# A change to a kernel

A Trainium2 kernel in raw Bass. Each change is traced through the code before it is run; then its result is given, and at the end why.

## The inputs

From the reference program:

~~~python
kernel_name = 'mk_flamingo_gated_d2_seqx_r4_5016f5'
~~~

The reference program's inputs, by name, type and shape:

~~~text
x: float32 [8, 256, 512]
ctx_2048: float32 [8, 256, 512]
g_xattn: float32 [2]
g_ffn: float32 [2]
L0_xattn_Wh: float32 [4, 128, 128]
L0_xattn_wg_w: float32 [512, 512]
L0_xattn_wo_w: float32 [512, 512]
L0_xattn_gn_gamma: float32 [512]
L0_xattn_gn_beta: float32 [512]
L0_ffn_W_up: float32 [512, 512]
L0_ffn_W_down: float32 [512, 512]
L0_ffn_W_gate: float32 [8, 512]
L0_ffn_W_expert: float32 [512, 512]
L1_ffn_w_gate: float32 [512, 64]
L1_ffn_w_shared_up: float32 [512, 256]
L1_ffn_w_shared_down: float32 [128, 512]
L1_ffn_w_up: float32 [64, 512, 128]
L1_ffn_w_down: float32 [64, 64, 512]
~~~

## The kernel

This version passes the check below. Parts that the changes do not touch are left out, as marked.

~~~python
from contextlib import ExitStack
import numpy as np
import concourse.bass as bass
from concourse import mybir
F32 = mybir.dt.float32
BF16 = mybir.dt.bfloat16
U32 = mybir.dt.uint32
ALU = mybir.AluOpType
ACT = mybir.ActivationFunctionType
AX = mybir.AxisListType
P = 128
NB, S, D = 8, 256, 512
T = S // P
# ... lines 14 to 21 left out
E1, HE, TOPK, CAP = 64, 64, 6, 256
HT = CAP // P
HC = 2 * HT
# ... lines 25 to 31 stand in the diff
XW = D + 2 * TAG
def decay_mask():
# ... lines 34 to 40 left out
def build(nc, io, out):
# ... lines 42 to 48 left out
    with ExitStack() as outer:
        def sem(name):
            return outer.enter_context(nc.semaphore(name))
        def sb(name, shape, dt=F32, ctx=outer):
            return ctx.enter_context(nc.sbuf_tensor(name, shape, dt))
        ident = sb("ident", [P, P])
        ident16 = sb("ident16", [P, P], BF16)
        ones32 = sb("ones32", [P, HD])
# ... lines 57 to 67 stand in the diff
            wo = sb("wo", [P, KC, D], ctx=mid)
            wupT = sb("wupT", [P, KC, D], ctx=mid)
# ... lines 70 to 75 left out
            gamma = sb("gamma", [P, KC], ctx=mid)
            beta = sb("beta", [P, KC], ctx=mid)
# ... lines 78 to 84 stand in the diff
                         nrT_d=nrT_d, w_in=[sem(f"w_in{u}") for u in range(4)],
                         gate_in=sem("gate_in"), wo_in=sem("wo_in"), ffn_in=sem("ffn_in"), route_in=sem("route_in"))
            start = nc.sbuf_base
            sb("arena", [P, 124 * 256], ctx=mid)
            put = lambda n, shape, kb, d=F32: nc.alloc_sbuf_tensor_at(n, shape, d, offset=start + int(1024 * kb))
            banks = mid.enter_context(nc.psum_tensor("banks", [P, 2 * KC, D], F32))
# ... lines 91 to 128 left out
def hold(eng, s, n, passed):
    eng.wait_ge(s, n)
# ... lines 131 to 137 stand in the diff
    put, banks = v["put"], v["banks"]
    mask = put("mask", [P, T, H0, S], 0)
    cT = [put(f"a_cT{u}", [P, KC, S], 8 + 4 * u) for u in range(2)]
# ... lines 141 to 149 left out
    gates = sb("gates", [P, 4])
# ... lines 151 to 164 left out
    xT_mm, xT_ok, q_mm, q_ok, v_mm, v_ok, s_mm = (sem("a_" + n) for n in "xT_mm xT_ok q_mm q_ok v_mm v_ok s_mm".split())
    stored = [sem(f"a_stored{u}") for u in range(2)]
    sc_chain, at_done, passed = sem("a_sc_chain"), sem("a_at_done"), sem("a_passed")
    consts_ok = sem("consts_ok")
    v.update(a_done=at_done, a_stored=stored, a_q_mm=q_mm, a_tanh=tg_done, a_consts=consts_ok, a_const=pool_c, a_v_ok=v_ok)
    def sync(sp):
# ... lines 171 to 205 left out
        last = NB // 2 - 1
# ... lines 207 to 209 left out
    def gpsimd(pool):
# ... lines 211 to 214 left out
        g.memset(ones32[:, :], 1.0).then_inc(consts_ok, 1)
# ... lines 216 to 224 stand in the diff
                            pattern=[[-1, P]], channel_multiplier=1).then_inc(pool_c, 1)
        g.affine_select(out=before16[:, :], in_=before16[:, :], compare_op=ALU.is_gt, fill=0.0, base=0,
                        pattern=[[1, P]], channel_multiplier=-1).then_inc(pool_c, 1)
        with pool.Fori(0, NB // 2) as i:
            for u in range(2):
                pool.wait_ge(var_ok, at(i, u))
                g.tensor_tensor(rstd[:, :], veps[:, :], mhalf[:, :], ALU.pow).then_inc(rstd_ok, 1)
    def scalar(act):
# ... lines 233 to 235 left out
        A = nc.scalar.activation
# ... lines 237 to 261 left out
    def vector(dve):
        n = [0]
        def link(ins, sem_, base):
            n[0] += 1
            ins.then_inc(sem_, 1)
            hold(dve, sem_, base + n[0], passed)
        nc.vector.memset(zeros[:, :], 0.0).then_inc(zero_set, 1)
        PER = 3
# ... lines 270 to 298 left out
        for j, part in enumerate(computed):
            dve.wait_ge(sc_chain, 2 + j)
            nc.vector.scalar_tensor_tensor(out=part(mask), in0=part(AT), scalar=-1.0, in1=part(AT), op0=ALU.mult, op1=ALU.max).then_inc(at_done, 1)
        for j, part in enumerate(computed):
# ... lines 303 to 305 left out
    def tensor(pe):
        mm = nc.tensor.matmul
# ... lines 308 to 324 left out
        def values(i, u):
# ... lines 326 to 329 left out
            for t in range(T):
                for h in range(H0):
                    last = mm(pY[:, t * D + h * P:t * D + (h + 1) * P], cT[u][:, h, t * P:(t + 1) * P], wh[:, h, :], start=True, stop=True)
            last.then_inc(v_mm, 1)
        def queries(i, u):
            pe.wait_ge(xT_ok, at(i, u))
            for h in range(H0):
                last = mm(pX[:, h * S:(h + 1) * S], gram[:, h, :], xnT[u][:, h, :], start=True, stop=True)
            last.then_inc(q_mm, 1)
        def scores(i, u):
            for h in range(H0):
                mm(pS[h // 2][:, (h % 2) * S:(h % 2 + 1) * S], cT[u][:, h, 0:P], qT[:, h, :], start=False, stop=False, skip_group_check=True)
                last = mm(pS[2][:, h * P:(h + 1) * P], cT[u][:, h, P:S], qT[:, h, P:S], start=False, stop=False, skip_group_check=True)
# ... lines 343 to 361 left out
        for k in range(3):
            last = mm(pS[k][:, :], zeros[:, 0:P], zeros[:, :], start=False, stop=True, skip_group_check=True)
        last.then_inc(s_mm, 1)
    return dict(sync=sync, gpsimd=gpsimd, scalar=scalar, vector=vector, tensor=tensor)
# ... lines 366 to 389 stand in the diff
LB = NB - 1
RELEASES = {
    "F.out0": ("n_ok", 2, 1), "F.out1": ("n_ok", 2, 2), "F.turnA": ("yT_ok", 2, 1), "F.turnB": ("yT_ok", 2, 2),
    "F.gateA": ("zT_ok", 2, 1), "F.gateB": ("zT_ok", 2, 2), "F.x1a": ("x1_ok", 2, 1), "F.x1b": ("x1_ok", 2, 2),
    "F.turn2A": ("x2T_ok", 2, 1), "F.turn2B": ("x2T_ok", 2, 2), "F.logits": ("gap_ok", 1, 1),
# ... lines 395 to 403 stand in the diff
def schedule():
# ... lines 405 to 437 left out
def main_loop(nc, io, outer, mid, v):
# ... lines 439 to 447 stand in the diff
    probs = [put(f"t_probs{k}", [P, G, D], 8 * k) for k in range(NP)]
    key = [put(f"b_key{u}", [P, T, D], 32 + 4 * u) for u in range(2)]
    qry = [put(f"b_qry{u}", [P, T, D], 40 + 4 * u) for u in range(2)]
# ... lines 451 to 456 left out
    xin = put("b_x", [P, T, D], 89)
    norm = put("f_norm", [P, T, D], 93)
    normT = put("f_normT", [P, KC, S], 97)
# ... lines 460 to 466 stand in the diff
    xT = [put(f"e_xT{u}", [P, 2, KC, CAP], 65 + 8 * u) for u in range(2)]
    e_acc = put("e_acc", [P, NT, D], 81)
    diag = [put(f"e_diag{u}", [P, TOPK // 2, P], 113 + 1.5 * u) for u in range(2)]
# ... lines 470 to 480 left out
    mrow = two("t_mrow", [P, D], BF16)
# ... lines 482 to 502 stand in the diff
    work = [banks[:, G + k, :] for k in range(NW)]
    pV = banks[:, G + NW, :]
    def bank(name, b):
        return work[WORK[name, b][0]]
    halves = lambda t: t[:, :].rearrange("p (k s) -> p k s", k=2)
    W = {}
    for name in (
            "o_mm", "nT_mm", "gate_mm", "x1_mm", "x2T_mm", "lg_mm", "up_mm", "ex_mm", "dn_mm",
            "s_mm", "mT_mm", "st_mm", "pv_mm", "z_mm",
            "x4T_mm", "gt_mm", "su_mm", "pos_mm",
            "f_chain", "t_chain", "r_chain",
# ... lines 514 to 524 stand in the diff
        sp.dma_start(xnT[:, :, :], xnT_d[b, :, :].rearrange("p (k s) -> p k s", k=KC)).then_inc(W["xnT_in"], 16)
        sp.dma_start(xin[:, :, :], io["x"][b, :, :].rearrange("(t p) d -> p t d", p=P)).then_inc(W["x_in"], 16)
    v["load_front"] = load_front
    def sync(sp):
# ... lines 529 to 549 left out
        def r_keep(b):
            sp.wait_ge(W["x4T_ok"], 2 * b + 2)
# ... lines 552 to 562 left out
    def gpsimd(pool):
# ... lines 564 to 569 stand in the diff
                g_.tensor_tensor(rstdF[:, :], vepsF[:, :], mhalf[:, :], ALU.pow).then_inc(W["f_rstd_ok"], 1)
            return stage
        def r_rsqrt(b):
            pool.wait_ge(W["r_var"], b + 1)
            g_.tensor_tensor(rstdR[:, :], vepsR[:, :], mhalf[:, :], ALU.pow).then_inc(W["r_rstd_ok"], 1)
        def last_rsqrt(t):
            def stage(b):
                pool.wait_ge(W["r_var"], last(b, t))
                g_.tensor_tensor(rstdR[:, t:t + 1], vepsR[:, t:t + 1], mhalf[:, t:t + 1], ALU.pow).then_inc(W["r_rstd_ok"], 1)
# ... lines 579 to 596 left out
        def add(g):
            def stage(b):
                pool.wait_ge(W["att_ok"], 2 * b + g + 1)
                since(pool, W[f"accst{b % 2}"], 16 * (b // 2))
                g_.tensor_tensor(acc[b % 2][:, g, :], xs[b % 2][:, g, :], att[:, :], ALU.add).then_inc(W["x3_ok"], 1)
# ... lines 602 to 616 left out
        def last_rows(t):
            def stage(b):
                pool.wait_ge(W["route_ok"], last(b, t))
                for k in range(TOPK):
                    send_row(b, t, k)
            return stage
        steps({"R.stats": r_rsqrt, "F.stats": f_rsqrt(1), "F.stats2": f_rsqrt(2), "F.stats3": f_rsqrt(3),
               "T.add0": add(0), "T.add1": add(1), "T.sum0a": sum_up(0, 1), "T.sum0b": sum_up(0, 2), "T.sum0c": sum_up(0, 3),
               "T.sum1a": sum_up(1, 1), "T.sum1b": sum_up(1, 2), "T.sum1c": sum_up(1, 3),
               "R.x0": send_rows(0), "R.x1": send_rows(1), "R.x2": send_rows(2), "R.x3": send_rows(3),
               "L.add0": add(0), "L.add1": add(1), "L.stats0": last_rsqrt(0), "L.stats1": last_rsqrt(1),
# ... lines 628 to 634 stand in the diff
                    act.wait_ge(v["gate_in"], 16 * 3)
                act.wait_ge(W["nT_mm"], 2 * b + half + 1)
                p = halves(bank(f"F.turn{'AB'[half]}", b))
# ... lines 638 to 640 left out
                done.then_inc(W["yT_ok"], 1)
            return stage
        def f_turn2(half):
            def stage(b):
                act.wait_ge(W["x2T_mm"], 2 * b + half + 1)
                A(normT[:, 2 * half:2 * half + 2, :], halves(bank(f"F.turn2{'AB'[half]}", b)), ACT.Copy).then_inc(W["x2T_ok"], 1)
            return stage
        def f_best(b):
            act.wait_ge(W["gap_ok"], b + 1)
            A(egap[:, :, :], gap[:, :, :], ACT.Exp).then_inc(W["egap_ok"], 1)
        def f_up(half):
            def stage(b):
                act.wait_ge(W["up_mm"], 2 * b + half + 1)
                A(hT[:, 2 * half:2 * half + 2, :], halves(bank(f"F.up{'AB'[half]}", b)), ACT.Relu).then_inc(W["uT_ok"], 1)
            return stage
        def rows_of(g):
            def stage(b):
                act.wait_ge(W["mT_mm"], 2 * b + g + 1)
                A(mrow[g][:, :], bank(f"{'TL'[b == LB]}.M{g}", b)[:, :].bitcast(BF16)[:, 0:D], ACT.Copy).then_inc(W["mrow_ok"], 1)
# ... lines 660 to 670 left out
        def last_exps(n):
            def stage(b):
# ... lines 673 to 678 left out
                A(probs[n % NP][:, :, :], quad[:, :, :], ACT.Exp, scale=SCALE1).then_inc(W["exp_ok"], 1)
            return stage
        def keep(g):
            def stage(b):
                act.wait_ge(W["pv_mm"], 8 * b + 4 * g + 4)
                since(act, W["x3_ok"], 2 * b + g)
                A(att[:, :], pV[:, :], ACT.Copy).then_inc(W["kept_ok"], 1)
            return stage
        def r_turn(half):
            def stage(b):
                act.wait_ge(W["x4T_mm"], 2 * b + half + 1)
# ... lines 690 to 708 stand in the diff
            act.dma_start(rows[p * n:(p + 1) * n, :].rearrange("(q r) d -> q r d", r=HC),
                          zero[:, 0:rows.shape[1]].unsqueeze(1).broadcast_to([P, HC, rows.shape[1]])).then_inc(W[done], 16)
        fills = [(xs_d, p, "xs_zero") for p in range(PAIRS)] + [(y_d, p, "y_zero") for p in range(NB * S * TOPK // (P * HC))]
        def clearing(stage, when):
# ... lines 713 to 715 left out
                    clear(*fills.pop(0))
# ... lines 717 to 727 stand in the diff
        for name in ("F.turnA", "F.turnB", "F.turn2A", "F.turn2B", "F.best", "F.upA", "F.upB"):
# ... lines 729 to 731 left out
        def shared_raw(c):
            def stage(b):
                act.wait_ge(W["su_mm"], c + 1)
                A(raw[c], bank(f"L.up{c}", b)[:, :], ACT.Copy).then_inc(W["raw_ok"], 1)
# ... lines 736 to 740 left out
    def vector(dve):
# ... lines 742 to 748 stand in the diff
            ins.then_inc(s, 1)
            dve.wait_ge(s, done[stream])
        def moments(stream, st, mv, veps, ok):
# ... lines 752 to 754 left out
            V.tensor_scalar(veps[:, :], mv[:, :, 1], (GN_EPS if ok == "f_var1" else LN_EPS), None, ALU.add).then_inc(W[ok[:5]], 1)
# ... lines 756 to 767 left out
            def stage(b):
                dve.wait_ge(W["yT_ok"], 2 * b + half + 1)
                dve.wait_ge(W["gate_mm"], 2 * b + half + 1)
                V.scalar_tensor_tensor(out=zT[:, 2 * half:2 * half + 2, :], in0=halves(quad[:, G - 1 - half, :] if b == 0 else bank(f"F.gate{'AB'[half]}", b)), scalar=0.0,
                                       in1=hT[:, 2 * half:2 * half + 2, :], op0=ALU.max, op1=ALU.mult).then_inc(W["zT_ok"], 1)
            return stage
        def f_res1(t):
            def stage(b):
                dve.wait_ge(W["x1_mm"], 2 * b + t + 1)
                if t == 0:
                    dve.wait_ge(W["x_in"], 16 * (b + 1))
                V.scalar_tensor_tensor(out=xs[b % 2][:, t, :], in0=bank(f"F.x1{'ab'[t]}", b)[:, :], scalar=tg_x[:, 0:1],
                                       in1=xin[:, t, :], op0=ALU.mult, op1=ALU.add).then_inc(W["x1_ok"], 1)
# ... lines 781 to 808 left out
            def stage(b):
                x = xs[b % 2]
                dve.wait_ge(W["ex_mm"], 2 * b + t + 1)
                V.scalar_tensor_tensor(out=x[:, t, :], in0=bank(f"F.expert{t}", b)[:, :], scalar=rw[:, 2, t:t + 1],
                                       in1=x[:, t, :], op0=ALU.mult, op1=ALU.add).then_inc(W["e_ok"], 1)
            return stage
        def f_down(t):
            def stage(b):
                x = xs[b % 2]
                dve.wait_ge(W["dn_mm"], 2 * b + t + 1)
                dve.wait_ge(W["e_ok"], 2 * b + t + 1)
                V.scalar_tensor_tensor(out=x[:, t, :], in0=bank(f"F.down{t}", b)[:, :], scalar=tg_f[:, 0:1], in1=x[:, t, :],
                                       op0=ALU.mult, op1=ALU.add).then_inc(W["x2_ok"], 1)
# ... lines 822 to 835 left out
            def stage(b):
                dve.wait_ge(W["s_mm"], 8 * b + n + 1)
                if m == 0:
                    since(dve, W["nmp_ok"], 2 * b + g - 1)
                V.tensor_reduce(nmx[g][:, m, :], quad[:, :, :], axis=AX.X, op=ALU.max, negate=True).then_inc(W["mx_ok"], 1)
# ... lines 841 to 852 left out
        def attended(g):
            def stage(b):
# ... lines 855 to 865 left out
                dve.wait_ge(W["kept_ok"], 2 * b + g + 1)
                V.scalar_tensor_tensor(out=att[:, :], in0=att[:, :], scalar=tg_x[:, 1:2], in1=rsum,
                                       op0=ALU.mult, op1=ALU.mult).then_inc(W["att_ok"], 1)
            return stage
        def r_stats(b):
# ... lines 871 to 875 left out
        def last_stats(t):
            def stage(b):
                dve.wait_ge(W["x3_ok"], 2 * b + t + 1)
                link("r", V.bn_stats(stR[:, t, :], acc[b % 2][:, t, :]))
# ... lines 880 to 885 stand in the diff
                if t == 0:
                    dve.wait_ge(W[f"xscat{b % 2}"], 16 * T * TOPK * (b // 2))
# ... lines 888 to 893 stand in the diff
            since(dve, W[f"xscat{b % 2}"], 16 * T * TOPK * (b // 2))
            since(dve, W["x4T_mm"], 2 * b)
# ... lines 896 to 972 stand in the diff
            stages[f"F.x1{'ab'[t]}"] = f_res1(t)
            stages[f"F.expert{t}"] = f_expert(t)
# ... lines 975 to 984 stand in the diff
    def tensor(pe):
        mm, tr = nc.tensor.matmul, nc.tensor.transpose
# ... lines 987 to 1011 left out
        def f_out(s):
            def stage(b):
                if s == 0:
# ... lines 1015 to 1021 stand in the diff
                    for t in range(T):
                        ins = mm(dst[:, h * P:(h + 1) * P], AT[:, t, h, s * P:(s + 1) * P],
# ... lines 1024 to 1026 left out
        def f_turn(half):
            def stage(b):
                pe.wait_ge(W["n_ok"], 2 * b + 2)
                transposes(open_bank(f"F.turn{'AB'[half]}", b), norm, half).then_inc(W["nT_mm"], 1)
            return stage
        def f_gate(half):
            def stage(b):
                if half == 0:
                    pe.wait_ge(W["xnT_in"], 16 * (b + 1))
                by_features(open_bank(f"F.gate{'AB'[half]}", b), wg, xnT, half).then_inc(W["gate_mm"], 1)
# ... lines 1037 to 1044 left out
            def stage(b):
                if b == 0:
                    pe.wait_ge(v["wo_in"], 16)
                pe.wait_ge(W["zT_ok"], 2 * b + 2)
                by_rows(open_bank(f"F.x1{'ab'[t]}", b)[:, :], zT, wo, t).then_inc(W["x1_mm"], 1)
            return stage
        def f_turn2(half):
            def stage(b):
                pe.wait_ge(W["x2n_ok"], b + 1)
                transposes(open_bank(f"F.turn2{'AB'[half]}", b), norm, half).then_inc(W["x2T_mm"], 1)
# ... lines 1055 to 1064 left out
            def stage(b):
                pe.wait_ge(W["x2T_ok"], 2 * b + 2)
                if b == 0:
                    pe.wait_ge(v["ffn_in"], 16 * 4)
                by_features(open_bank(f"F.up{'AB'[half]}", b), wupT, normT, half).then_inc(W["up_mm"], 1)
            return stage
        def f_expert(t):
            def stage(b):
                pe.wait_ge(W["x2T_ok"], 2 * b + 2)
                by_rows(open_bank(f"F.expert{t}", b)[:, :], normT, wexp, t).then_inc(W["ex_mm"], 1)
            return stage
        def f_down(t):
            def stage(b):
                pe.wait_ge(W["uT_ok"], 2 * b + 2)
                by_rows(open_bank(f"F.down{t}", b)[:, :], hT, wdnT, t).then_inc(W["dn_mm"], 1)
# ... lines 1080 to 1109 left out
            def stage(b):
                pe.wait_ge(W["nmp_ok"], 2 * b + g + 1)
                dst = open_bank(f"{'TL'[b == LB]}.M{g}", b)[:, :].bitcast(BF16)
                for m in range(KC):
                    ins = tr(dst[:, m * P:(m + 1) * P], nmp[:, m, :, :].rearrange("p h k -> p (h k)"), ident16[:, :])
                ins.then_inc(W["mT_mm"], 1)
# ... lines 1116 to 1144 left out
            def stage(b):
                dst = open_bank(f"T.Z{g}", b)
                pe.wait_ge(W["sum_ok"], 3 * (2 * b + g) + 3)
                for q in range(G):
                    ins = mm(dst[q * HD:(q + 1) * HD, :], ones32[:, :], psum0[:, q, :], start=True, stop=True)
                ins.then_inc(W["z_mm"], 1)
            return stage
        def r_turn(half):
            def stage(b):
                pe.wait_ge(W["x4n_ok"], b + 1)
                if b == 0:
                    pe.wait_ge(v["route_in"], 16 * 3)
                transposes(open_bank(f"R.turn{'AB'[half]}", b), normR[b % 2], half).then_inc(W["x4T_mm"], 1)
            return stage
        def r_gates(b):
            pe.wait_ge(W["x4T_ok"], 2 * b + 2)
            dst = open_bank("R.gates", b)
            for t in range(T):
                ins = by_rows(dst[:, t * E1:(t + 1) * E1], normRT, wg1, t)
            ins.then_inc(W["gt_mm"], 1)
        def last_turn(t):
            def stage(b):
                pe.wait_ge(W["x4n_ok"], last(b, t))
                dst = open_bank(f"L.turn{t}", b)
# ... lines 1169 to 1172 left out
        def last_gates(t):
            def stage(b):
                pe.wait_ge(W["x4T_ok"], 2 * b + t + 1)
                by_rows(open_bank(f"L.gates{t}", b)[:, 0:E1], normRT, wg1, t).then_inc(W["gt_mm"], 1)
            return stage
        def last_pos(t):
            def stage(b):
# ... lines 1180 to 1186 stand in the diff
                if c == 0:
# ... lines 1188 to 1190 left out
                if c == LB:
                    pe.wait_ge(W["x4T_ok"], 2 * b + 2)
                by_features(open_bank(f"L.up{c}", b), wsu, normRT if c == LB else nrT[c], 0).then_inc(W["su_mm"], 1)
            return stage
        def r_pos(b):
            pe.wait_ge(W["m_ok"], b + 1)
# ... lines 1197 to 1203 stand in the diff
        for t in range(T):
# ... lines 1205 to 1225 left out
    v.update(W=W, quad=quad, work=work, pV=pV, xg=xg, eo=eo, xT=xT, e_acc=e_acc, diag=diag, shT=shT, raw=raw)
    return dict(sync=sync, gpsimd=gpsimd, scalar=scalar, vector=vector, tensor=tensor)
def experts(nc, io, out, outer, mid, v):
    XB, OB = 4, 4
    HC = HT * 2
    HALF = TOPK // 2
    sem = lambda n: outer.enter_context(nc.semaphore(n))
    sb = lambda n, s, d=F32: mid.enter_context(nc.sbuf_tensor(n, s, d))
    ident, comb_all = v["ident"], v["comb_all"]
# ... lines 1235 to 1241 left out
    W, xg, eo, xT, acc, diag, shT, wsd, raw, tg_f = (v[n] for n in "W xg eo xT e_acc diag shT wsd raw tg_f".split())
# ... lines 1243 to 1298 left out
        g_ = nc.gpsimd
# ... lines 1300 to 1311 left out
        A = nc.scalar.activation
# ... lines 1313 to 1360 left out
        V = nc.vector
# ... lines 1362 to 1429 left out
    def tensor(pe):
        mm, tr = nc.tensor.matmul, nc.tensor.transpose
        def transpose(p, e):
# ... lines 1433 to 1435 left out
            for t in range(HT):
                since(pe, (xA_ok, xB_ok)[t], 2 * p + e)
                for k in range(KC):
                    last = tr(pT[t][:, k * P:(k + 1) * P], xg[u][:, HT * e + t, k * P:(k + 1) * P], ident[:, :])
                last.then_inc(T_mm, 1)
        def up(p, j):
# ... lines 1442 to 1449 left out
            for k in range(KC):
                for e in range(2):
                    last = mm(pU[j][HE * e:HE * (e + 1), 0:CAP], wu[u][:, e, k, j * HE:(j + 1) * HE],
                              xT[p % 3][:, e, k, :], start=(k == 0), stop=(k == KC - 1))
            last.then_inc((gate_mm, up_mm)[j], 1)
        def down(p, t):
# ... lines 1456 to 1460 left out
            for e in range(2):
                last = mm(pD[2 * t + e][:, :], hT[p % 2][HE * e:HE * (e + 1), t * P:(t + 1) * P], wd[u][HE * e:HE * (e + 1), :],
                          start=True, stop=True)
# ... lines 1464 to 1470 stand in the diff
            for e in range(2):
                transpose(p, e)
        pe.wait_ge(W["kept_ok"], 2 * NB)
# ... lines 1474 to 1482 left out
        def halves(i):
# ... lines 1484 to 1494 left out
            for k in range(HALF):
                last = mm(pD[i % HC][:, :], diag[i % 2][:, k, :], parts[u][:, k, :], start=False, stop=(k == HALF - 1))
# ... lines 1497 to 1516 left out
        "gates": c(np.concatenate([np.tile(a(g_xattn)[None, :], (P, 1)), np.tile(a(g_ffn)[None, :], (P, 1))], axis=1)),
# ... lines 1518 to 1540 left out
~~~

## The check

Each version is built for the chip and then run in the instruction-level simulator with its race detector on. The run must end, and the outputs must be finite and agree with the reference within bounds. A version can fail by a data race, a semaphore race, a deadlock, NaN or inf, wrong values, a read of memory that it has not written, or a refusal by the build. The simulator fills memory that was never written with NaN and refuses most reads of bytes that still belong to an earlier tile.

## Change 1, to the kernel above

~~~diff
--- before.py
+++ after.py
@@ -25,7 +25,7 @@
 SH = 128
 GN_EPS, LN_EPS = 1e-3, 1e-5
 SCALE1 = float(1.0 / np.sqrt(np.float32(HD)))
-SKIP = 1.0e6
+ROWS_END = 1 << 15
 NOWHERE = 1 << 20
 PAIRS = E1 // 2
 TAG = 8
@@ -57,11 +57,10 @@
         ones16 = sb("ones16", [P, P], BF16)
         before16 = sb("before16", [P, P], BF16)
         mhalf = sb("mhalf", [P, T])
-        iota_e = sb("iota_e", [P, E1])
-        tok_f = sb("tok_f", [P, 1])
+        iota_e = sb("iota_e", [P, E1 + TAG])
+        place_e = sb("place_e", [P, E1])
         tg_x = sb("tg_x", [P, 2])
         tg_f = sb("tg_f", [P, 2])
-        iota_k = sb("iota_k", [P, TAG])
         comb_all = sb("comb_all", [P, NT, TOPK])
         with ExitStack() as mid:
             wg = sb("wg", [P, KC, D], ctx=mid)
@@ -78,7 +77,7 @@
             AT = sb("AT", [P, T, H0, S], ctx=mid)
             zero = sb("zero", [P, XW], ctx=mid)
             constants = dict(ident=ident, ident16=ident16, ones32=ones32, ones16=ones16, before16=before16, mhalf=mhalf,
-                             iota_e=iota_e, tok_f=tok_f, tg_x=tg_x, tg_f=tg_f, comb_all=comb_all, iota_k=iota_k)
+                             iota_e=iota_e, place_e=place_e, tg_x=tg_x, tg_f=tg_f, comb_all=comb_all)
             weights = dict(wg=wg, wo=wo, wupT=wupT, wdnT=wdnT, wexp=wexp, wg0=wg0, wg1=wg1, wsu=wsu, wsd=wsd,
                            gamma=gamma, beta=beta, AT=AT, zero=zero)
             drams = dict(xnT_d=xnT_d, v_d=v_d, xs_d=xs_d, y_d=y_d, acc_d=acc_d,
@@ -131,7 +130,7 @@
     eng.sem_inc(passed, 1)
 def setup_and_scores(nc, io, outer, mid, v):
     ident, ident16, ones32, ones16, before16 = (v[n] for n in "ident ident16 ones32 ones16 before16".split())
-    mhalf, iota_e, tok_f, tg_x, tg_f, AT = (v[n] for n in "mhalf iota_e tok_f tg_x tg_f AT".split())
+    mhalf, iota_e, place_e, tg_x, tg_f, AT = (v[n] for n in "mhalf iota_e place_e tg_x tg_f AT".split())
     xnT_d, v_d = (v[n] for n in "xnT_d v_d".split())
     sem = lambda n: outer.enter_context(nc.semaphore(n))
     sb = lambda n, s, d=F32: mid.enter_context(nc.sbuf_tensor(n, s, d))
@@ -216,9 +215,8 @@
         g.memset(ones16[:, :], 1.0).then_inc(consts_ok, 1)
         g.memset(v["zero"][:, :], 0.0).then_inc(consts_ok, 1)
         g.memset(mhalf[:, :], -0.5).then_inc(pool_c, 1)
-        g.iota(iota_e[:, :], pattern=[[1, E1]], base=0, channel_multiplier=0, allow_small_or_imprecise_dtypes=True).then_inc(consts_ok, 1)
-        g.iota(tok_f[:, :], pattern=[[0, 1]], base=0, channel_multiplier=TOPK, allow_small_or_imprecise_dtypes=True).then_inc(consts_ok, 1)
-        g.iota(v["iota_k"][:, :], pattern=[[1, TAG]], base=-NOWHERE, channel_multiplier=0, allow_small_or_imprecise_dtypes=True).then_inc(consts_ok, 1)
+        g.iota(iota_e[:, :], pattern=[[1, E1 + TAG]], base=0, channel_multiplier=0, allow_small_or_imprecise_dtypes=True).then_inc(consts_ok, 1)
+        g.iota(place_e[:, :], pattern=[[-CAP, E1]], base=ROWS_END, channel_multiplier=0, allow_small_or_imprecise_dtypes=True).then_inc(consts_ok, 1)
         pool.wait_ge(pool_c, 4)
         for m in (ident, ident16):
             g.affine_select(out=m[:, :], in_=m[:, :], compare_op=ALU.not_equal, fill=1.0, base=0,
@@ -366,24 +364,24 @@
 ORDER = [(u.split("+")[0], int(u.split("+")[1])) for u in """
 F.out0+0 T.sum1a+2 T.Q7+2 F.stats+0 F.out1+0 T.V4+2 T.sum1b+2 T.S0+1 T.V5+2 F.norm+0 T.cT+1 T.S1+1 F.gateA+0 T.sum1c+2 F.turnA+0 T.S2+1
 T.A1+2 T.add0+2 T.V6+2 T.V7+2 T.Z1+2 F.turnB+0 F.gateB+0 T.S3+1 T.P0+1 T.add1+2 R.acc+2 R.x0+3 R.stats+2 F.x1a+0 T.S4+1 R.x1+3 T.M0+1
-R.norm+2 F.x1b+0 T.Q0+1 R.turnA+2 F.stats2+0 R.turnB+2 R.keep+2 F.next+0 R.x2+3 T.Q1+1 T.sum0a+1 R.gates+2 F.turn2A+0 F.norm2+0 F.turn2B+0
-T.S5+1 R.x3+3 T.V0+1 F.logits+0 T.V1+1 F.best+0 T.S6+1 F.upA+0 R.sigmoid+2 T.S7+1 T.P1+1 F.upB+0 R.hot+2 T.Q2+1 F.weight+0 T.M1+1
-F.expert0+0 F.keys+0 T.Q3+1 F.expert1+0 R.pos+2 R.slots+2 R.places+2 T.Q4+1 T.sum0b+1 T.sum0c+1 F.down0+0 T.Q5+1 F.down1+0 T.V2+1 T.Q6+1
+R.norm+2 F.x1b+0 T.Q0+1 R.turnA+2 F.stats2+0 R.turnB+2 R.keep+2 F.next+0 R.x2+3 T.Q1+1 T.sum0a+1 R.gates+2 F.turn2A+0 F.norm2+0 F.turn2B+0 R.top+2
+T.S5+1 R.x3+3 T.V0+1 F.logits+0 T.V1+1 F.best+0 T.S6+1 F.upA+0 T.S7+1 T.P1+1 F.upB+0 T.Q2+1 F.weight+0 T.M1+1
+F.expert0+0 F.keys+0 T.Q3+1 F.expert1+0 R.pos+2 R.slots+2 R.weigh+2 T.Q4+1 T.sum0b+1 T.sum0c+1 F.down0+0 T.Q5+1 F.down1+0 T.V2+1 T.Q6+1
 F.stats3+0 F.norm3+0 T.A0+1 T.Z0+1 T.V3+1
 """.split()]
 STEPS = 7
 ENDING = [(u.split("/")[0], int(u.split("/")[1])) for u in """
 T.sum1a/5 T.Q7/5 F.out0/7 T.S0/6 F.out1/7 T.V4/5 T.sum1b/5 F.stats/7 T.S1/6 T.V5/5 T.cT/6 F.norm/7 T.S2/6 T.sum1c/5 T.A1/5 T.add0/5 T.V6/5
 F.turnA/7 T.V7/5 T.Z1/5 F.turnB/7 T.add1/5 T.S3/6 F.gateA/7 R.x0/4 R.stats/5 F.gateB/7 R.x1/4 T.S4/6 T.P0/6 F.keys/7 R.acc/5 F.x1a/7
-R.norm/5 T.S5/6 T.M0/6 F.x1b/7 R.turnA/5 R.turnB/5 F.stats2/7 F.next/7 R.x2/4 T.Q0/6 F.norm2/7 R.gates/5 T.S6/6 F.turn2A/7 F.turn2B/7 T.V0/6
-R.x3/4 T.sum0a/6 F.logits/7 T.S7/6 R.sigmoid/5 T.sum0b/6 T.P1/6 F.upA/7 T.Q1/6 T.sum0c/6 F.upB/7 F.best/7 T.Q2/6 R.hot/5 F.weight/7 T.M1/6
-F.expert0/7 R.slots/5 R.places/5 R.x0/5 R.pos/5 T.Q3/6 T.V1/6 F.down0/7 R.keep/5 T.Q4/6 F.expert1/7 T.Q5/6 R.x1/5 F.down1/7 T.V2/6 L.load/7
+R.norm/5 T.S5/6 T.M0/6 F.x1b/7 R.turnA/5 R.turnB/5 F.stats2/7 F.next/7 R.x2/4 T.Q0/6 F.norm2/7 R.gates/5 T.S6/6 R.top/5 F.turn2A/7 F.turn2B/7 T.V0/6
+R.x3/4 T.sum0a/6 F.logits/7 T.S7/6 T.sum0b/6 T.P1/6 F.upA/7 T.Q1/6 T.sum0c/6 F.upB/7 F.best/7 T.Q2/6 F.weight/7 T.M1/6
+F.expert0/7 R.slots/5 R.weigh/5 R.x0/5 R.pos/5 T.Q3/6 T.V1/6 F.down0/7 R.keep/5 T.Q4/6 F.expert1/7 T.Q5/6 R.x1/5 F.down1/7 T.V2/6 L.load/7
 T.Q6/6 F.stats3/7 T.V3/6 T.Z0/6 F.norm3/7 R.x2/5 T.Q7/6 T.V4/6 T.cT/7 R.acc/6 T.A0/6 R.x3/5 L.S0/7 T.sum1a/6 T.V5/6 T.V6/6 L.S1/7 T.add0/6
 L.S2/7 L.S3/7 T.sum1b/6 L.up0/7 L.S4/7 T.V7/6 L.P0/7 T.sum1c/6 L.S5/7 T.A1/6 L.M0/7 T.add1/6 T.Z1/6 L.Q0/7 R.stats/6 R.x0/6 L.Q1/7 R.norm/6
-L.S6/7 R.turnA/6 R.turnB/6 L.S7/7 L.P1/7 R.gates/6 L.Q2/7 L.M1/7 R.sigmoid/6 L.add0/7 R.hot/6 L.V0/7 L.Q3/7 R.slots/6 L.V1/7 R.x1/6 L.Q4/7
-R.pos/6 R.places/6 L.A0/7 L.V2/7 L.Q5/7 L.V3/7 L.Q6/7 L.stats0/7 R.x2/6 L.V4/7 L.Q7/7 L.V5/7 L.norm0/7 L.V6/7 L.add1/7 L.V7/7 L.turn0/7
-L.gates0/7 L.up1/7 L.A1/7 L.sigmoid0/7 L.stats1/7 L.pos0/7 R.keep/6 L.hot0/7 L.turn1/7 L.gates1/7 L.up2/7 L.norm1/7 L.pos1/7 L.slots0/7
-R.x3/6 L.up3/7 L.places0/7 L.up4/7 L.sigmoid1/7 L.hot1/7 L.rows0/7 L.slots1/7 L.up5/7 L.rows1/7 L.up6/7 L.places1/7 L.up7/7
+L.S6/7 R.turnA/6 R.turnB/6 L.S7/7 L.P1/7 R.gates/6 L.Q2/7 L.M1/7 R.top/6 L.add0/7 L.V0/7 L.Q3/7 R.slots/6 L.V1/7 L.stats0/7 R.x1/6 L.Q4/7
+R.pos/6 R.weigh/6 L.A0/7 L.V2/7 L.Q5/7 L.V3/7 L.Q6/7 R.x2/6 L.V4/7 L.Q7/7 L.V5/7 L.norm0/7 L.V6/7 L.add1/7 L.V7/7 L.turn0/7
+L.gates0/7 L.up1/7 L.A1/7 L.top0/7 L.stats1/7 L.pos0/7 R.keep/6 L.turn1/7 L.gates1/7 L.up2/7 L.slots0/7 L.norm1/7 L.pos1/7
+R.x3/6 L.up3/7 L.top1/7 L.up4/7 L.rows0/7 L.slots1/7 L.weigh0/7 L.up5/7 L.rows1/7 L.up6/7 L.weigh1/7 L.up7/7
 """.split()]
 NW = 3
 NP = 4
@@ -395,9 +393,9 @@
     "F.upA": ("uT_ok", 2, 1), "F.upB": ("uT_ok", 2, 2), "F.expert0": ("e_ok", 2, 1), "F.expert1": ("e_ok", 2, 2),
     "F.down0": ("x2_ok", 2, 1), "F.down1": ("x2_ok", 2, 2),
     "T.M0": ("mrow_ok", 2, 1), "T.M1": ("mrow_ok", 2, 2), "T.Z0": ("sums_ok", 2, 1), "T.Z1": ("sums_ok", 2, 2),
-    "R.turnA": ("x4T_ok", 2, 1), "R.turnB": ("x4T_ok", 2, 2), "R.gates": ("eg_ok", 1, 1), "R.pos": ("pos_ok", 1, 1),
+    "R.turnA": ("x4T_ok", 2, 1), "R.turnB": ("x4T_ok", 2, 2), "R.gates": ("top_ok", 1, 1), "R.pos": ("pos_ok", 1, 1),
     "L.M0": ("mrow_ok", 2, 1), "L.M1": ("mrow_ok", 2, 2), "L.V0": ("sums_ok", 2, 1), "L.V4": ("sums_ok", 2, 2),
-    "L.turn0": ("x4T_ok", 2, 1), "L.turn1": ("x4T_ok", 2, 2), "L.gates0": ("eg_ok", 1, 1), "L.gates1": ("eg_ok", 1, 2),
+    "L.turn0": ("x4T_ok", 2, 1), "L.turn1": ("x4T_ok", 2, 2), "L.gates0": ("top_ok", 1, 1), "L.gates1": ("top_ok", 1, 2),
     "L.pos0": ("pos_ok", 1, 1), "L.pos1": ("pos_ok", 1, 2),
 } | {f"L.up{c}": ("raw_ok", 0, c + 1) for c in range(NB)}
 QUADS = {f"{p}.{u}{n}": (s, n + 1) for u, s in (("S", "mx_ok"), ("Q", "exp_ok")) for n in range(8) for p in "TL"}
@@ -439,9 +437,9 @@
     sem = lambda n: outer.enter_context(nc.semaphore(n))
     sb = lambda n, s, d=F32: mid.enter_context(nc.sbuf_tensor(n, s, d))
     ident, ident16, ones32, ones16, before16 = (v[n] for n in "ident ident16 ones32 ones16 before16".split())
-    mhalf, iota_e, tok_f, tg_x, tg_f, AT = (v[n] for n in "mhalf iota_e tok_f tg_x tg_f AT".split())
+    mhalf, iota_e, place_e, tg_x, tg_f, AT = (v[n] for n in "mhalf iota_e place_e tg_x tg_f AT".split())
     wg, wo, wupT, wdnT, wexp, wg0, wg1, wsu, wsd = (v[n] for n in "wg wo wupT wdnT wexp wg0 wg1 wsu wsd".split())
-    gamma, beta, comb_all, iota_k, zero = (v[n] for n in "gamma beta comb_all iota_k zero".split())
+    gamma, beta, comb_all, zero = (v[n] for n in "gamma beta comb_all zero".split())
     xnT_d, v_d, xs_d, y_d, acc_d, nrT_d, w_in = (v[n] for n in "xnT_d v_d xs_d y_d acc_d nrT_d w_in".split())
     two = lambda name, shape, dt=F32: [sb(f"{name}{u}", shape, dt) for u in range(2)]
     put, banks, at_done, stored, consts_ok = (v[n] for n in "put banks a_done a_stored a_consts".split())
@@ -460,7 +458,7 @@
     hT = put("f_hT", [P, KC, S], 101)
     zT = put("f_zT", [P, KC, S], 105)
     cT = put("b_cT", [P, KC, S], 109)
-    ohp = put("r_ohp", [P, T, TOPK, E1], 113)
+    rsum = put("t_rsum", [P, D], 113)[:, :]
     nrT = [put(f"r_nrT{b}", [P, KC, S], 81 + 4 * b) for b in range(LB)]
     xg = [put(f"e_xg{u}", [P, HC, XW], 8.25 * u) for u in range(4)]
     eo = [put(f"e_eo{u}", [P, HC, D], 33 + 8 * u) for u in range(4)]
@@ -482,21 +480,20 @@
     normRT = sb("r_normT", [P, KC, S])
     raw = [t[:, 0:2, :].rearrange("p k s -> p (k s)") for t in nrT + [normRT]]
     stR, mvR, vepsR, rstdR = sb("r_st", [P, T, 6]), sb("r_mv", [P, T, 2]), sb("r_veps", [P, T]), sb("r_rstd", [P, T])
-    eg = sb("r_eg", [P, T, E1])
-    score = sb("r_score", [P, T, E1])
     top = sb("r_top", [P, T, 8])
     topi = sb("r_topi", [P, T, 8], U32)
     topf = [normR[u][:, :, D:D + TAG] for u in range(2)]
     tokk = [normR[u][:, :, D + TAG:XW] for u in range(2)]
-    onehot = sb("r_onehot", [P, T, TOPK, E1], BF16)
-    chosen = sb("r_chosen", [P, T, E1])
+    marked = sb("r_marked", [P, T, E1 + TAG])
     chosen16 = sb("r_chosen16", [P, T, E1], BF16)
     cum = sb("r_cum", [P, E1])
-    cum16 = sb("r_cum16", [P, T, E1], BF16)
-    post = sb("r_post", [P, T, E1])
-    rsum = ohp[:, :, :, :].rearrange("p t k e -> p (t k e)")[:, 0:D]
-    pos = sb("r_pos", [P, T, TOPK])
-    small = sb("r_small", [P, 4, T, TOPK])
+    cum16 = sb("r_cum16", [P, E1], BF16)
+    room = sb("r_room", [P, T, E1])
+    left = sb("r_left", [P, T, E1])
+    slot = sb("r_slot", [P, T, E1])
+    slot8 = sb("r_slot8", [P, T, 8])
+    etop = sb("r_etop", [P, T, 8])
+    sig = sb("r_sig", [P, T, 8])
     wsum = sb("r_wsum", [P, 2, T])
     xaddr = two("r_xaddr", [P, T, TOPK], U32)
     quad = banks[:, 0:G, :]
@@ -514,11 +511,13 @@
             "f_var", "f_rstd_ok", "n_ok", "zT_ok", "x1_ok", "x2n_ok", "gap_ok", "e_ok", "x2_ok", "q_ok",
             "mx_ok", "nmp_ok", "sum_ok", "sums_ok", "att_ok", "x3_ok",
             "r_var", "r_rstd_ok", "x4n_ok", "m_ok", "pos_ok", "route_ok", "shT_ok",
-            "yT_ok", "x2T_ok", "uT_ok", "egap_ok", "mrow_ok", "exp_ok", "kept_ok", "x4T_ok", "eg_ok", "raw_ok", "es_ok",
+            "yT_ok", "x2T_ok", "uT_ok", "egap_ok", "mrow_ok", "exp_ok", "kept_ok", "x4T_ok", "top_ok", "etop_ok", "raw_ok", "es_ok",
             "zero_ok",
             "nr_kept", "nr_in", "nr_last", "x_in", "xnT_in", "val_in", "cT_in", "key_in0", "key_in1", "accst0", "accst1", "xscat0", "xscat1", "xs_zero", "y_zero"):
         W[name] = sem("b_" + name)
     last = lambda b, t: b + 1 + t
+    def tiles(b, t):
+        return (range(T), slice(0, T), b + 1) if t is None else ((t,), slice(t, t + 1), last(b, t))
     def load_front(sp, b):
         sp.wait_ge(stored[b % 2], 2 * 16 * (b // 2 + 1))
         sp.dma_start(val[:, :, :], v_d[b, :, :].rearrange("p (t d) -> p t d", t=T)).then_inc(W["val_in"], 16)
@@ -564,6 +563,12 @@
         g_ = nc.gpsimd
         g_.memset(nmp[:, :, :, :], 0.0).then_inc(W["zero_ok"], 1)
         g_.memset(cum[:, :], 0.0).then_inc(W["zero_ok"], 1)
+        pool.wait_ge(at_done, 4)
+        for u in range(2):
+            g_.iota(tokk[u], pattern=[[TOPK * P, T], [1, TAG]], base=u * TOPK * S - NOWHERE, channel_multiplier=TOPK,
+                    allow_small_or_imprecise_dtypes=True).then_inc(W["zero_ok"], 1)
+            g_.iota(topf[u][:, :, TOPK:TAG], pattern=[[0, T], [1, TAG - TOPK]], base=E1, channel_multiplier=0,
+                    allow_small_or_imprecise_dtypes=True).then_inc(W["zero_ok"], 1)
         def f_rsqrt(k):
             def stage(b):
                 pool.wait_ge(W["f_var"], 3 * b + k)
@@ -628,7 +633,7 @@
                "L.rows0": last_rows(0), "L.rows1": last_rows(1)})
     def scalar(act):
         A = nc.scalar.activation
-        act.wait_ge(consts_ok, 6)
+        act.wait_ge(consts_ok, 5)
         def f_affine(half):
             def stage(b):
                 if b == 0:
@@ -690,19 +695,17 @@
                 since(act, W["nr_kept"], 16 * b)
                 A(normRT[:, 2 * half:2 * half + 2, :], halves(bank(f"R.turn{'AB'[half]}", b)), ACT.Copy).then_inc(W["x4T_ok"], 1)
             return stage
-        def r_gates(b):
-            act.wait_ge(W["gt_mm"], b + 1)
-            A(eg[:, :, :], bank("R.gates", b)[:, 0:T * E1].rearrange("p (t e) -> p t e", t=T), ACT.Exp, scale=-1.0).then_inc(W["eg_ok"], 1)
+        def r_exps(part):
+            def stage(b):
+                each, ts, n = tiles(b, part)
+                act.wait_ge(W["top_ok"], n)
+                A(etop[:, ts, :], top[:, ts, :], ACT.Exp, scale=-1.0).then_inc(W["etop_ok"], 1)
+            return stage
         def last_turn(t):
             def stage(b):
                 act.wait_ge(W["x4T_mm"], 2 * b + t + 1)
                 act.wait_ge(W["nr_kept"], 16 * b)
                 A(normRT[:, :, t * P:(t + 1) * P], bank(f"L.turn{t}", b)[:, :].rearrange("p (k s) -> p k s", k=KC), ACT.Copy).then_inc(W["x4T_ok"], 1)
-            return stage
-        def last_gates(t):
-            def stage(b):
-                act.wait_ge(W["gt_mm"], last(b, t))
-                A(eg[:, t, :], bank(f"L.gates{t}", b)[:, 0:E1], ACT.Exp, scale=-1.0).then_inc(W["eg_ok"], 1)
             return stage
         def clear(rows, p, done):
             n = P * HC
@@ -717,11 +720,11 @@
             return both
         stages = {"F.turnA": f_affine(0), "F.turnB": f_affine(1), "F.turn2A": f_turn2(0), "F.turn2B": f_turn2(1), "F.best": f_best,
                   "F.upA": f_up(0), "F.upB": f_up(1), "T.M0": rows_of(0), "T.M1": rows_of(1), "T.V3": keep(0), "T.V7": keep(1),
-                  "R.turnA": r_turn(0), "R.turnB": r_turn(1), "R.gates": r_gates,
+                  "R.turnA": r_turn(0), "R.turnB": r_turn(1), "R.pos": r_exps(None),
                   "L.M0": rows_of(0), "L.M1": rows_of(1), "L.V3": keep(0), "L.V7": keep(1)}
         for t in range(T):
             stages[f"L.turn{t}"] = last_turn(t)
-            stages[f"L.gates{t}"] = last_gates(t)
+            stages[f"L.pos{t}"] = r_exps(t)
         for s in range(NG * KC):
             stages[f"T.Q{s}"] = exps(s)
             stages[f"L.Q{s}"] = last_exps(s)
@@ -742,7 +745,7 @@
         V = nc.vector
         done = {"f": 0, "t": 0, "r": 0}
         dve.wait_ge(v["a_tanh"], 2)
-        dve.wait_ge(consts_ok, 6)
+        dve.wait_ge(consts_ok, 5)
         def link(stream, ins):
             s = W[stream + "_chain"]
             done[stream] += 1
@@ -880,6 +883,8 @@
                 link("r", V.bn_aggr(mvR[:, t, :], stR[:, t, :]))
                 V.tensor_scalar(vepsR[:, t:t + 1], mvR[:, t, 1:2], LN_EPS, None, ALU.add).then_inc(W["r_var"], 1)
             return stage
+        def next_tokens(b):
+            V.tensor_scalar(tokk[b % 2], tokk[b % 2], float(2 * TOPK * S), None, ALU.add)
         def last_norm(t):
             def stage(b):
                 dve.wait_ge(W["r_rstd_ok"], last(b, t))
@@ -888,6 +893,8 @@
                     dve.wait_ge(W["x4T_mm"], 2 * b)
                 V.tensor_scalar(normR[b % 2][:, t, 0:D], acc[b % 2][:, t, :], mvR[:, t, 0:1], rstdR[:, t:t + 1],
                                 ALU.subtract, ALU.mult).then_inc(W["x4n_ok"], 1)
+                if t == 0:
+                    next_tokens(b)
             return stage
         def r_norm(b):
             dve.wait_ge(W["r_rstd_ok"], b + 1)
@@ -896,77 +903,66 @@
             for t in range(T):
                 ins = V.tensor_scalar(normR[b % 2][:, t, 0:D], acc[b % 2][:, t, :], mvR[:, t, 0:1], rstdR[:, t:t + 1], ALU.subtract, ALU.mult)
             ins.then_inc(W["x4n_ok"], 1)
-        def tiles(b, t):
-            return (range(T), slice(0, T), b + 1) if t is None else ((t,), slice(t, t + 1), last(b, t))
-        def r_sigmoid(part):
+            if b >= 2:
+                next_tokens(b)
+        def r_top(part):
             def stage(b):
                 each, ts, n = tiles(b, part)
-                dve.wait_ge(W["eg_ok"], n)
-                link("r", V.tensor_scalar(eg[:, ts, :], eg[:, ts, :], 1.0, None, ALU.add))
-                link("r", V.reciprocal(score[:, ts, :], eg[:, ts, :]))
+                if b == 0:
+                    dve.wait_ge(W["zero_ok"], 6)
+                dve.wait_ge(W["gt_mm"], n)
+                p = lambda t: bank("R.gates", b)[:, t * E1:(t + 1) * E1] if part is None else bank(f"L.gates{t}", b)[:, 0:E1]
                 for t in each:
-                    ins = V.max(top[:, t, :], score[:, t, :])
+                    ins = V.max(top[:, t, :], p(t))
                 link("r", ins)
                 for t in each:
-                    ins = V.max_index(topi[:, t, :], top[:, t, :], score[:, t, :])
+                    ins = V.max_index(topi[:, t, :], top[:, t, :], p(t))
+                ins.then_inc(W["top_ok"], 1)
+                dve.wait_ge(W["top_ok"], n)
+                link("r", V.tensor_copy(topf[b % 2][:, ts, 0:TOPK], topi[:, ts, 0:TOPK]))
+                for t in each:
+                    ins = V.match_replace(out=marked[:, t, :], in_to_replace=topf[b % 2][:, t, :], in_values=iota_e[:, :], imm_value=-1.0)
+                if part != 1:
+                    V.tensor_copy(cum16[:, :], cum[:, :])
                 link("r", ins)
-                link("r", V.tensor_copy(topf[b % 2][:, ts, :], topi[:, ts, :]))
-            return stage
-        def r_hot(part):
+                V.tensor_scalar(chosen16[:, ts, :], marked[:, ts, 0:E1], 0.0, None, ALU.is_lt).then_inc(W["m_ok"], 1)
+                ins = V.scalar_tensor_tensor(out=room[:, ts, :], in0=marked[:, ts, 0:E1], scalar=0.0,
+                                             in1=place_e[:, :].unsqueeze(1).broadcast_to([P, len(each), E1]), op0=ALU.is_lt, op1=ALU.mult)
+                link("r", ins)
+                if part is None:
+                    for t in each:
+                        link("r", V.tensor_tensor(cum[:, :], cum[:, :], chosen16[:, t, :], ALU.add))
+            return stage
+        def r_slots(part):
             def stage(b):
                 each, ts, n = tiles(b, part)
+                u = b % 2
+                dve.wait_ge(W["pos_mm"], n)
+                p = bank("R.pos" if part is None else f"L.pos{part}", b)[:, 0:len(each) * E1].rearrange("p (t e) -> p t e", t=len(each))
+                link("r", V.tensor_tensor(left[:, ts, :], room[:, ts, :], p, ALU.subtract))
+                V.scalar_tensor_tensor(out=slot[:, ts, :], in0=p, scalar=float(CAP), in1=left[:, ts, :], op0=ALU.is_lt, op1=ALU.mult).then_inc(W["pos_ok"], 1)
+                dve.wait_ge(W["pos_ok"], n)
                 for t in each:
-                    ins = V.tensor_tensor(onehot[:, t, :, :], iota_e[:, :].unsqueeze(1).broadcast_to([P, TOPK, E1]),
-                                          topf[b % 2][:, t, 0:TOPK].unsqueeze(2).broadcast_to([P, TOPK, E1]), ALU.is_equal)
+                    ins = V.max(slot8[:, t, :], slot[:, t, :])
                 link("r", ins)
-                link("r", V.tensor_reduce(chosen[:, ts, :], onehot[:, ts, :, :].rearrange("p t k e -> p t e k"), axis=AX.X, op=ALU.add))
-                V.tensor_copy(chosen16[:, ts, :], chosen[:, ts, :])
-                if b == 0:
-                    dve.wait_ge(W["zero_ok"], 2)
-                for t in each:
-                    V.tensor_copy(cum16[:, t, :], cum[:, :])
-                    link("r", V.tensor_tensor(cum[:, :], cum[:, :], chosen[:, t, :], ALU.add))
-                dve.sem_inc(W["m_ok"], 1)
-                link("r", V.tensor_reduce(wsum[:, 0, ts], top[:, ts, 0:TOPK], axis=AX.X, op=ALU.add))
-                link("r", V.reciprocal(wsum[:, 1, ts], wsum[:, 0, ts]))
-            return stage
-        def r_slots(part):
-            def stage(b):
-                each, ts, n = tiles(b, part)
-                dve.wait_ge(W["pos_mm"], n)
-                p = bank("R.pos" if part is None else f"L.pos{part}", b)
-                link("r", V.tensor_copy(post[:, ts, :], p[:, 0:len(each) * E1].rearrange("p (t e) -> p t e", t=len(each))))
-                dve.sem_inc(W["pos_ok"], 1)
-                for t in each:
-                    ins = V.tensor_tensor(ohp[:, t, :, :], onehot[:, t, :, :],
-                                          post[:, t, :].unsqueeze(1).broadcast_to([P, TOPK, E1]), ALU.mult)
-                link("r", ins)
-                link("r", V.tensor_reduce(pos[:, ts, :], ohp[:, ts, :, :], axis=AX.X, op=ALU.add))
-            return stage
-        def r_places(part):
-            def stage(b):
-                each, ts, n = tiles(b, part)
-                fits, a_, b_, r_ = (small[:, k, ts, :] for k in range(4))
-                u = b % 2
-                V.tensor_scalar(fits, pos[:, ts, :], float(CAP), None, ALU.is_lt)
-                V.tensor_scalar(b_, pos[:, ts, :], float(P), -float(2 * P - 1), ALU.is_ge, ALU.mult)
-                link("r", V.scalar_tensor_tensor(out=r_, in0=topf[u][:, ts, 0:TOPK], scalar=float(P), in1=pos[:, ts, :], op0=ALU.mult, op1=ALU.add))
-                for t in each:
-                    link("r", V.tensor_scalar(tokk[u][:, t, :], iota_k[:, :], tok_f[:, 0:1], None, ALU.add))
-                    link("r", V.tensor_scalar(tok_f[:, :], tok_f[:, :], float(TOPK * P), None, ALU.add))
-                V.scalar_tensor_tensor(out=r_, in0=r_, scalar=2.0, in1=b_, op0=ALU.mult, op1=ALU.add)
-                link("r", V.tensor_scalar(a_, fits, -SKIP, SKIP, ALU.mult, ALU.add))
                 if part != 1:
                     since(dve, W[f"xscat{u}"], 16 * T * TOPK * (b // 2))
-                V.tensor_tensor(xaddr[u][:, ts, :], r_, a_, ALU.add).then_inc(W["route_ok"], 1)
-                link("r", V.tensor_tensor(b_, fits, top[:, ts, 0:TOPK], ALU.mult))
+                V.tensor_scalar(xaddr[u][:, ts, :], slot8[:, ts, 0:TOPK], -1.0, float(ROWS_END), ALU.mult, ALU.add).then_inc(W["route_ok"], 1)
+            return stage
+        def r_weigh(part):
+            def stage(b):
+                each, ts, n = tiles(b, part)
+                dve.wait_ge(W["etop_ok"], n)
+                link("r", V.tensor_scalar(etop[:, ts, :], etop[:, ts, :], 1.0, None, ALU.add))
+                link("r", V.reciprocal(sig[:, ts, :], etop[:, ts, :]))
+                link("r", V.tensor_reduce(wsum[:, 0, ts], sig[:, ts, 0:TOPK], axis=AX.X, op=ALU.add))
+                link("r", V.reciprocal(wsum[:, 1, ts], wsum[:, 0, ts]))
                 for t in each:
-                    V.tensor_scalar(comb_all[:, b * T + t, :], b_[:, t - each[0], :], wsum[:, 1, t:t + 1], tg_f[:, 1:2], ALU.mult, ALU.mult)
+                    V.tensor_scalar(comb_all[:, b * T + t, :], sig[:, t, 0:TOPK], wsum[:, 1, t:t + 1], tg_f[:, 1:2], ALU.mult, ALU.mult)
             return stage
         stages = {"G.gateA": f_gate(0), "G.gateB": f_gate(1), "F.stats": f_stats, "F.norm": f_norm, "F.stats2": f_stats2, "F.norm2": f_norm2, "F.best": f_best, "F.weight": f_weight,
                   "F.stats3": f_stats3, "F.norm3": f_norm3, "T.P0": parts(0), "T.P1": parts(1), "T.A0": attended(0), "T.A1": attended(1),
-                  "R.stats": r_stats, "R.norm": r_norm, "R.sigmoid": r_sigmoid(None), "R.hot": r_hot(None),
-                  "R.slots": r_slots(None), "R.places": r_places(None),
+                  "R.stats": r_stats, "R.norm": r_norm, "R.top": r_top(None), "R.slots": r_slots(None), "R.weigh": r_weigh(None),
                   "L.P0": parts(0), "L.P1": parts(1), "L.A0": attended(0), "L.A1": attended(1)}
         for t in range(T):
             stages[f"F.gate{'AB'[t]}"] = f_gate(t)
@@ -975,10 +971,9 @@
             stages[f"F.down{t}"] = f_down(t)
             stages[f"L.stats{t}"] = last_stats(t)
             stages[f"L.norm{t}"] = last_norm(t)
-            stages[f"L.sigmoid{t}"] = r_sigmoid(t)
-            stages[f"L.hot{t}"] = r_hot(t)
+            stages[f"L.top{t}"] = r_top(t)
             stages[f"L.slots{t}"] = r_slots(t)
-            stages[f"L.places{t}"] = r_places(t)
+            stages[f"L.weigh{t}"] = r_weigh(t)
         for n in range(KC * NG):
             stages[f"T.S{n}"] = stages[f"L.S{n}"] = maxima(n)
         steps(stages)
@@ -1015,7 +1010,7 @@
                     pe.wait_ge(W["val_in"], 16 * (b + 1))
                     if b == 0:
                         pe.wait_ge(at_done, 4)
-                        pe.wait_ge(consts_ok, 6)
+                        pe.wait_ge(consts_ok, 5)
                         pe.wait_ge(v["a_v_ok"], NB + 1)
                 dst = open_bank(f"F.out{s}", b)
                 for h in range(H0):
@@ -1180,7 +1175,9 @@
                 pe.wait_ge(W["m_ok"], last(b, t))
                 dst = open_bank(f"L.pos{t}", b)
                 mm(dst[:, 0:E1], before16[:, :], chosen16[:, t, :], start=True, stop=False)
-                mm(dst[:, 0:E1], ones16[:, :], cum16[:, t, :], start=False, stop=True).then_inc(W["pos_mm"], 1)
+                if t == 1:
+                    mm(dst[:, 0:E1], ones16[:, :], chosen16[:, 0, :], start=False, stop=False)
+                mm(dst[:, 0:E1], ones16[:, :], cum16[:, :], start=False, stop=True).then_inc(W["pos_mm"], 1)
             return stage
         def shared_up(c):
             def stage(b):
@@ -1197,7 +1194,9 @@
             dst = open_bank("R.pos", b)
             for t in range(T):
                 mm(dst[:, t * E1:(t + 1) * E1], before16[:, :], chosen16[:, t, :], start=True, stop=False)
-                ins = mm(dst[:, t * E1:(t + 1) * E1], ones16[:, :], cum16[:, t, :], start=False, stop=True)
+                if t == 1:
+                    mm(dst[:, t * E1:(t + 1) * E1], ones16[:, :], chosen16[:, 0, :], start=False, stop=False)
+                ins = mm(dst[:, t * E1:(t + 1) * E1], ones16[:, :], cum16[:, :], start=False, stop=True)
             ins.then_inc(W["pos_mm"], 1)
         stages = {"G.first": first_gate, "G.second": second_gate, "F.logits": f_logits, "T.M0": rows_of(0), "T.M1": rows_of(1), "T.Z0": sums(0), "T.Z1": sums(1),
                   "R.gates": r_gates, "R.pos": r_pos, "L.M0": rows_of(0), "L.M1": rows_of(1)}
@@ -1464,7 +1463,7 @@
             last.then_inc(dn_mm, 1)
         pe.wait_ge(W["x4T_ok"], T * NB)
         pe.wait_ge(W["sums_ok"], T * NB)
-        pe.wait_ge(W["eg_ok"], NB - 1 + T)
+        pe.wait_ge(W["top_ok"], NB - 1 + T)
         pe.wait_ge(W["pos_ok"], NB - 1 + T)
         pe.wait_ge(W["raw_ok"], NB)
         for p in range(2):
~~~

### Trace

1. The diff in order.
   - Constants: SKIP becomes ROWS_END = 32768.
   - `iota_e` grows from 64 to 72 columns, `place_e` [P, 64] is new, and `tok_f` and `iota_k` go. The unpacking follows.
   - Pool setup: three constant iotas become two, so consts_ok waits drop from 6 to 5.
   - ORDER and ENDING: sigmoid/hot/places become top/weigh, and some ending units move, `L.stats0/7` and `L.slots0/7` among them.
   - RELEASES: `eg_ok` becomes `top_ok` for the gate banks.
   - Buffers: `ohp` is replaced by `rsum` at 113, and small SBUF tensors change.
   - Semaphores `top_ok` and `etop_ok` are new, and `tiles` moves outward.
   - Pool main: four tag iotas increment `zero_ok`.
   - ACT: `r_exps` runs at R.pos/L.pos.
   - DVE: `next_tokens`, `r_top` and `r_weigh` are new, and `r_slots` is rewritten.
   - PE: position matmuls use one `cum16` plus `chosen16[:, 0, :]`. The experts' wait is renamed.

2. Constants. Three iotas gave the former total of 6, so three other increments remain (ones32, ones16, zero). Two iotas now give 3 + 2 = 5. The three printed waits say 5. This count agrees.

3. Tags. `zero_ok` receives 2 memsets plus 2 × 2 iotas = 6, and `r_top` at b = 0 waits for 6. `tokk[u]` is 8 wide, with pattern [[768, T], [1, 8]] and base 1536u − 1048576. `next_tokens` adds 3072 on b = 2 through 7: in `r_norm` for b = 2..6 and in `last_norm(0)` for b = 7. At b = 7 the base is 1536 + 3·3072 = 10752 = 7·1536, which is right. The add follows the xscat wait on the same normR buffer. The values stay below 2^24 and are exact.

4. Is the top-k arithmetic right? `V.max` takes logits directly, and sigmoid is monotone. Each instruction has one PSUM tensor input, which the Trainium skill's PSUM page allows for VectorE. `match_replace` takes eight values: six expert ids and 64, 65. The latter two fall in columns 64..65 of `marked`, outside 0:E1, so exactly six of the 64 become −1.0. `room` holds 32768 − 256e where chosen and 0 elsewhere. `left` is `room − p`, and `slot` keeps it when p < 256. With e = 3, p = 10, the slot is 31990 and the address is 778 = 3·256 + 10. Overflow gives 0 and so address 32768, beyond 16384 rows; the handling of that address in the send lines is left out.

5. Slots are sorted by expert, while weights are sorted by score. Does that mismatch? Each row is normR with its whole topf and tokk tags, so all six rows sent for one token are identical, and swapping send order changes nothing if the expert picks its tag by id. That pick is left out. No fault is shown.

6. PE sums. For t = 0: before16·chosen[0] + ones·cum16. For t = 1, ones·chosen[0] is added. `cum16` is copied before either tile is added and `part != 1` skips it for the last tile, so both agree. `L.top1` writes neither `cum16` nor `chosen16[:, 0]`. `cum` need not grow in the last batch. Counts per partition are at most 16, exact in bf16.

7. Gate bank and `top` reuse. The last `max_index` increments `top_ok`: b + 1 for ordinary batches, 8 and 9 for the last. RELEASES matches with ("top_ok", 1, 1) and (…, 2), and the experts' wait is 9. ACT reads `top` after `top_ok`; DVE overwrites it only after `R.weigh` waited for `etop_ok`. R.weigh/5 precedes R.top/6, and R.weigh/6 precedes L.top0/7; the last two tiles use separate slices. `etop` is protected the same way. ACT issues `r_exps` at R.pos, later in the list than R.weigh/5, yet it needs only `top_ok`, already given, so that wait can be met.

8. `rsum` occupies 2 KiB at 113. `diag` lies over it in the experts' phase, as `ohp` did; the end-phase waits are partly left out. The old 6 KiB overlay no longer has routing writes at all, so the exposure shrinks.

9. Moved units. The new ENDING row reads `R.top/6 L.add0/7 L.V0/7 L.Q3/7 R.slots/6 L.V1/7 L.stats0/7 R.x1/6 L.Q4/7`, and the next `R.pos/6 R.weigh/6 L.A0/7`. Both `L.stats0` (`last_stats(0)`) and `L.A0` (`attended(0)`) are DVE stages. Can DVE run `L.stats0/7` before `L.A0/7`?
   `last_stats(0)` begins `dve.wait_ge(W["x3_ok"], 2 * b + t + 1)`, which at b = 7, t = 0 is 15.
   `x3_ok` is incremented by Pool's `add(g)`, twice a batch; batches 0..6 supply 14. The fifteenth is `L.add0/7`.
   That stage waits `pool.wait_ge(W["att_ok"], 2 * b + g + 1)`, again 15.
   `att_ok` is incremented by `attended(g)`, twice a batch: 14 from T.A0/T.A1 of batches 0..6. The fifteenth is `L.A0/7`, placed after `L.stats0/7` on the same DVE queue.

10. Does anything break that loop? Pool reaches L.add0/7 and stops there; its later last_rsqrt cannot help. DVE stands at value 14 and never issues `L.A0/7`. The Trainium skill's PSUM page states the VectorE queue is strict FIFO, so the later stage cannot pass. In the old list `L.stats0/7` came after `L.A0/7`. For other batches the order holds: T.A1/5 precedes R.stats/5, T.A1/6 precedes R.stats/6. The body of `steps` is left out; the printed stage names and lists give per-engine issue in list order, and no printed line resorts by dependency.

11. The other moved unit, `L.slots0/7`, now precedes `L.norm1/7`. `L.norm1/7` needs `r_rstd_ok` 9, from Pool's `L.stats1/7`, which DVE has already served with L.stats1. `L.slots0` needs `pos_mm` 8 from PE at L.pos0/7, whose `m_ok` 8 came from L.top0. PE stages before L.pos0 need nothing listed behind `L.slots0/7`. That pair closes.

12. Forecast. The arithmetic, counts and buffer guards of the new routing hold in the printed lines. The DVE–Pool cycle in the last batch occurs on every schedule: DVE waits for x3_ok = 15, Pool for att_ok = 15, and the only producer of the latter sits behind the DVE wait. The run should stop there.

Verdict before the run: it deadlocks (chance of passing: 7 in 100).

### Result

The version deadlocked.

~~~text
DeadlockException: Deadlock detected!
simulate(): machine quiescent with 15 timeline(s) still parked — deadlock:
  Core 0: DVE waits for PL, PL waits for DVE.
  The program has branches, so an instruction said to be still to come may never run.
  Core 0: DVE is stuck at I-4496 (BNStats, kernel.py:882): b_x3_ok (Sem176) is 14 and must be >= 15. PL I-1183 (TensorTensor, kernel.py:606) would add 1, but comes 1 instruction
~~~

## Trying a fix

Step 9 names it: DVE's `BNStats` in `L.stats0/7` finds `b_x3_ok` at 14, needs 15; Pool's `TensorTensor` at 606, which would add 1, is `L.add0/7`, awaiting `L.A0/7` behind it. The message is cut. Only `ENDING` must put `L.A0/7` first; the waits are true data dependencies.

~~~diff
--- before.py
+++ after.py
@@ -379,6 +379,6 @@
 T.Q6/6 F.stats3/7 T.V3/6 T.Z0/6 F.norm3/7 R.x2/5 T.Q7/6 T.V4/6 T.cT/7 R.acc/6 T.A0/6 R.x3/5 L.S0/7 T.sum1a/6 T.V5/6 T.V6/6 L.S1/7 T.add0/6
 L.S2/7 L.S3/7 T.sum1b/6 L.up0/7 L.S4/7 T.V7/6 L.P0/7 T.sum1c/6 L.S5/7 T.A1/6 L.M0/7 T.add1/6 T.Z1/6 L.Q0/7 R.stats/6 R.x0/6 L.Q1/7 R.norm/6
-L.S6/7 R.turnA/6 R.turnB/6 L.S7/7 L.P1/7 R.gates/6 L.Q2/7 L.M1/7 R.top/6 L.add0/7 L.V0/7 L.Q3/7 R.slots/6 L.V1/7 L.stats0/7 R.x1/6 L.Q4/7
-R.pos/6 R.weigh/6 L.A0/7 L.V2/7 L.Q5/7 L.V3/7 L.Q6/7 R.x2/6 L.V4/7 L.Q7/7 L.V5/7 L.norm0/7 L.V6/7 L.add1/7 L.V7/7 L.turn0/7
+L.S6/7 R.turnA/6 R.turnB/6 L.S7/7 L.P1/7 R.gates/6 L.Q2/7 L.M1/7 R.top/6 L.add0/7 L.V0/7 L.Q3/7 R.slots/6 L.V1/7 R.x1/6 L.Q4/7
+R.pos/6 R.weigh/6 L.A0/7 L.V2/7 L.Q5/7 L.V3/7 L.Q6/7 L.stats0/7 R.x2/6 L.V4/7 L.Q7/7 L.V5/7 L.norm0/7 L.V6/7 L.add1/7 L.V7/7 L.turn0/7
 L.gates0/7 L.up1/7 L.A1/7 L.top0/7 L.stats1/7 L.pos0/7 R.keep/6 L.turn1/7 L.gates1/7 L.up2/7 L.slots0/7 L.norm1/7 L.pos1/7
 R.x3/6 L.up3/7 L.top1/7 L.up4/7 L.rows0/7 L.slots1/7 L.weigh0/7 L.up5/7 L.rows1/7 L.up6/7 L.weigh1/7 L.up7/7
~~~

DVE now issues `L.A0/7` before `L.stats0/7`, so `att_ok` reaches 15, `L.add0/7` supplies the fifteenth `x3_ok`, and the statistics can start. Pool and DVE still meet `L.stats0/7` before `L.norm0/7`, and `L.stats1/7` already follows `L.A1/7`. No count, buffer or bank-using unit moves. The remaining risk is a race or wrong routing value that the early stop hid, in the end phase or in left-out consumers; the printed guards make that unlikely. Chance of passing: 88 in 100.

The patched version passed the check.

The run confirms that restoring `L.stats0/7` to its place behind `L.A0/7` ends the deadlock and that no second fault was hidden behind it in the simulator; the patched version was not run on a chip. The patch cures the fault, adds no wait, and keeps the new routing. It gives up only the early place of `L.stats0/7`, which could never have run there. Placing `L.A0/7` earlier would break the same cycle, but was not tried.

## Why change 1 failed

The rule is that an engine's queue runs in order, so a semaphore wait can end only if its increment does not depend on a later instruction of that same queue, directly or through another engine. The Trainium skill's PSUM page states strict FIFO for VectorE and GpSimdE. Before the change the list order alone protected these lines, with `L.stats0/7` behind `L.A0/7`; the waits were the same. A chip would hang too (not run).

The trace in hindsight. The forecast before the run was right, and steps 9 and 10 decided it.

Step 8 is false in "The old 6 KiB overlay". `ohp` was [P, T, TOPK, E1] in fp32, so 2 × 6 × 64 × 4 = 3072 bytes per partition, or 3 KiB.

The patched version keeps the routing arithmetic, the tags and the counts of steps 2 to 7, so the check accepts them. It also accepts `L.norm1/7` after `L.slots0/7` from step 11. Step 5's tag pick, step 4's handling of address 32768, step 8's end-phase waits and the body of `steps` in step 10 rested on left-out lines.

To carry over. When a change moves units in a hand-written issue list shared by several engines, take every wait of each moved stage, and of the stages it was moved past, compute its value for that batch, and follow its producer through the other engines, with whatever stands before that producer on its queue. Check that no link of the chain lies later on the waiting stage's own in-order queue.
